# A change to a kernel

A Trainium2 kernel in raw Bass. Each change is traced through the code before it is run; then its result is given, and at the end why.

## The inputs

From the reference program:

~~~python
kernel_name = 'mk_metaformer_d1_conv_nchw256_r4_01f3b1'
~~~

The reference program's inputs, by name, type and shape:

~~~text
x: float32 [8, 64, 32, 32]
L0_conv_Wqkv: float32 [192, 64]
L0_conv_bqkv: float32 [192]
L0_conv_Wout: float32 [64, 64]
L0_conv_bout: float32 [64]
L0_ffn_Wr: float32 [64, 8]
L0_ffn_br: float32 [8]
L0_ffn_W1: float32 [8, 64, 128]
L0_ffn_b1: float32 [8, 128]
L0_ffn_W2: float32 [8, 128, 64]
L0_ffn_b2: float32 [8, 64]
L0_ffn_gamma: float32 [64]
L0_ffn_beta: float32 [64]
~~~

## The kernel

This version passes the check below. Parts that the changes do not touch are left out, as marked.

~~~python
from contextlib import ExitStack
import concourse.bass as bass
from concourse import mybir
from concourse.alu_op_type import AluOpType as ALU
F32 = mybir.dt.float32
F16 = mybir.dt.float16
BF16 = mybir.dt.bfloat16
U32 = mybir.dt.uint32
ACT = mybir.ActivationFunctionType
AX_X = mybir.AxisListType.X
P = 128
B, C, N = 8, 64, 1024
NP = B // 2
CH = N // P
G2 = 2 * CH
HALF = N // 2
HEADS = 8
D = C // HEADS
E, F = 8, 128
TOP = 2
RSQRT = 13.314428630185905
RS_A0, RS_A1, RS_A2, RS_A3 = -3.0727744284785232, 1.6324990948619877, 2.8033168883754556, 4.4108093219280375
CAPACITY = float(-(-(B * N * 5 // 4) // E))
EPS_C, EPS_T = 1e-6, 1e-5
S_U, S_W = 16.0, 64.0
_COLS = [("wT", 3 * C + E), ("wvT", C), ("woT", C), ("bk", C), ("b2T", E), ("b1T", E), ("br", E),
         ("bq", 1), ("bv", 1), ("bout", 1), ("gamma", 1), ("beta", 1)]
_CONS = [("ident", P), ("cen2", P), ("cend", P), ("mean2", 32), ("mask", C)]
_CONB = [("sel", CH * P), ("identb", P), ("cenr", C)]
def offsets(cols):
    at, out = 0, {}
    for name, n in cols:
        out[name] = (at, at + n)
        at += n
    return out, at
OFF_W, W_COLS = offsets(_COLS)
OFF_C, C_COLS = offsets(_CONS)
OFF_B, B_COLS = offsets(_CONB)
def build_program(nc, x_tok, x_cha, small, w12, consts, constb, out):
    with ExitStack() as ctx:
        def sb(name, shape, dt=F32):
            return ctx.enter_context(nc.sbuf_tensor(name, shape, dt))
        def sem(name):
            return ctx.enter_context(nc.semaphore(name))
# ... lines 45 to 48 left out
        XT = sb("XT", [P, NP, N])
        X = sb("X", [P, NP, N])
        T = sb("T", [P, NP, N])
        UT = sb("UT", [P, NP, CH, P + 2])
        U = sb("U", [P, NP, N])
        SQ = sb("SQ", [P, 2, N])
        UF = sb("UF", [P, NP, N])
        HI = sb("HI", [P, NP, N], F16)
        LO = sb("LO", [P, NP, N], F16)
        ST = sb("ST", [P, B, N], F16)
        H = sb("H", [P, 2, 2, N])
        ZS, V, OUT = U, XT, XT
        w1f = SQ[:, 0, :]
# ... lines 62 to 65 left out
        w2c = sb("w2c", [P, E * C])
# ... lines 67 to 77 left out
        A = sb("A", [P, 2, 2, C])
        B1s = sb("B1s", [P, 2, 2, C])
        MTs = sb("MTs", [P, NP, C])
        bvbd = sb("bvbd", [P, 2])
        cbs = sb("cbs", [P, B])
        RW = sb("RW", [P, 2, HALF])
        bst2 = sb("bst2", [P, NP, CH, 6])
# ... lines 85 to 91 left out
        RR = sb("RR", [3 * G2, 2, P], BF16)
        sw = sb("sw", [P, NP * P])
        wrbd = sb("wrbd", [P, 32])
        SR = sb("SR", [P, 2, 2 * P])
        brz = sb("brz", [P, 2 * P])
        ones_m = sb("ones_m", [P, P])
        rout = sb("rout", [P, 4, B * E])
# ... lines 99 to 105 left out
        iota = sb("iota", [P, E])
# ... lines 107 to 113 left out
        def w(name, p0=0, p1=P):
            a, b = OFF_W[name]
            return wsm[p0:p1, a:b]
        def cf(name, p0=0, p1=P):
            a, b = OFF_C[name]
            return cst[p0:p1, a:b]
        def cb(name, p0=0, p1=P):
            a, b = OFF_B[name]
            return cstb[p0:p1, a:b]
        def moments_of(bank):
            return bank.rearrange("p (s h q r) -> p s h q r", s=2, h=2, r=32)[:, :, :, :, 0:2]
        def by_half(ap):
            return ap.rearrange("p (q h b) -> p h q b", h=2, b=2)
        WQ, WK = slice(0, C), slice(C, 2 * C)
        pA = ctx.enter_context(nc.psum_tensor("pA", [P, N], F32))
        pB = ctx.enter_context(nc.psum_tensor("pB", [P, N], F32))
        pC = ctx.enter_context(nc.psum_tensor("pC", [P, N], F32))
        pS = ctx.enter_context(nc.psum_tensor("pS", [P, HALF], F32))
        pM = ctx.enter_context(nc.psum_tensor("pM", [P, HALF], F32))
        ut, cv, tt = pA, pC, pA
        rb = [[pB[:, HALF:N], pA[:, HALF:N]], [pS[:, :], pM[:, :]], [pC[:, 0:HALF], pC[:, HALF:N]], [pS[:, :], pM[:, :]]]
        h_ps, y_ps = [pA, pB], pC
        G1 = P + 2
        small_bank = [pS, pB]
        def pair_view(ap):
            return ap.rearrange("p (l c) -> p l c", l=2)
# ... lines 140 to 143 left out
        ps_aw = pB[:, 0:HALF]
        ps_b1, ps_mt, ps_cb = ps_p1, ps_vb, [q[:, 388:392] for q in small_bank]
        ps_w1 = [pM[:, :], pB[:, HALF:N]]
        ps_w2 = [pM[:, 0:HALF // 2], pB[:, HALF:HALF + HALF // 2]]
        ps_st, ps_sc = pM, [pS, pB]
        ps_rt3 = [q[0:3 * G2, 0:P // 2].bitcast(BF16) for q in (pS, pS, pS, pB)]
        rb3 = [[pS[:, :], pS[:, :]]] * (NP - 1) + [[pB[:, HALF:N], pA[:, HALF:N]]]
# ... lines 151 to 158 left out
        s_st = [sem(f"s_st{p}") for p in range(NP + 1)]
        s_out = [sem(f"s_out{p}") for p in range(NP)]
        names = ("ones wz iota onesm brzz brz wrz wrd w1f wcp wcv bvz bvd gram gs tb u p1 p1s s_ps sms exs a_sb b1 b1s mt mts "
                 "cbs conv t st sr w1p w1h w1l w2p w2v pow1 tt bt sc red2 pow2 rb hi lo lgm lg lr rexp1 rexp2 "
                 "half_tanh rx1 rx2 rx3 wkd top w1g "
                 "g2 b1d c2d mm1 gelu mm2 zs sq3 row3 rw3 mom3 red3 pow3 s3 rt3 rr3 rb3 vv tbeta dve pool").split()
        s = {n: sem("s_" + n) for n in names}
        block = ctx.enter_context(nc.Block())
        def split3(engine, link, b, n, src, done):
            to = slice(b, b + n)
            link(engine.tensor_copy(R3[:, to, 0, :], src))
            engine.tensor_tensor(rd[:, to, :], src, R3[:, to, 0, :], ALU.subtract)
            link(engine.tensor_tensor(R3[:, to, 1, :], src, R3[:, to, 0, :], ALU.subtract))
            engine.tensor_tensor(R3[:, to, 2, :], rd[:, to, :], R3[:, to, 1, :], ALU.subtract).then_inc(done, 1)
        def add_residual(engine, queue, p, h):
            queue.wait_ge(s["vv"], 2 * p + h + 1)
            queue.wait_ge(s["tbeta"], p + 1)
            cols = slice(h * HALF, (h + 1) * HALF)
            engine.tensor_tensor(OUT[:, p, cols], V[:, p, cols], T[:, p, cols], ALU.add).then_inc(s_fin[2 * p + h], 1)
# ... lines 178 to 211 left out
        def _(act):
# ... lines 213 to 224 left out
            def evac_gram(g):
                act.wait_ge(s["gram"], g + 1)
                nc.scalar.copy(Gs[:, g, :], ps_g[g]).then_inc(s["gs"], 1)
            def evac_u(p):
                act.wait_ge(s["tb"], p + 1)
                nc.scalar.copy(U[:, p, :], ut[:, :]).then_inc(s["u"], 1)
            def softmax_exp(g):
                act.wait_ge(s["sms"], g + 1)
                for l in range(2):
                    last = nc.scalar.activation(Ex[:, g, l, :], sm[:, g, l, :], ACT.Exp, bias=nmx[:, g, l:l + 1],
                                                accum_out=ssum[:, g, 0, l:l + 1])
                last.then_inc(s["exs"], 1)
            def evac_b1(g):
                act.wait_ge(s["b1"], g + 1)
                nc.scalar.copy(B1s[:, g, :, :], ps_b1[g]).then_inc(s["b1s"], 1)
            def evac_mt(g):
                act.wait_ge(s["mt"], g + 1)
                nc.scalar.copy(MTs[:, 2 * g:2 * g + 2, :], ps_mt[g]).then_inc(s["mts"], 1)
            def split_w1(h):
                act.wait_ge(s["w1p"], h + 1)
                src = ps_w1[h].rearrange("p (e f) -> p e f", f=F)
                e = slice(h * E // 2, (h + 1) * E // 2)
                nc.scalar.mul(w1hl[:, e, 0, :], src, S_W).then_inc(s["w1h"], 1)
                nc.scalar.mul(w1f[:, h * HALF:(h + 1) * HALF], ps_w1[h], S_W).then_inc(s["w1f"], 1)
            def evac_scores(p):
                act.wait_ge(s["st"], p + 1)
                if p >= 2:
                    act.wait_ge(s["sc"], p - 1)
                nc.scalar.copy(SR[:, p % 2, :], ps_st[:, 0:2 * P]).then_inc(s["sr"], 1)
            def round_hi(p, b):
                act.wait_ge(s_uf[2 * p + b], 1)
                cols = slice(b * HALF, (b + 1) * HALF)
                nc.scalar.copy(HI[:, p, cols], UF[:, p, cols]).then_inc(s["hi"], 1)
            def add_beta(p):
                nc.scalar.activation(T[:, p, :], T[:, p, :], ACT.Identity, bias=w("beta")).then_inc(s["tbeta"], 1)
            act.wait_ge(s["wcp"], 1)
            nc.scalar.mul(wTc[:, WQ], ps_aw[:, 0:C], D ** -0.5)
            nc.scalar.copy(wTc[:, C:3 * C], ps_aw[:, C:3 * C])
            nc.scalar.mul(bqs[:, :], w("bq"), D ** -0.5)
            nc.scalar.copy(b2c[:, :], ps_aw[:, 260:260 + E])
            act.wait_ge(s["wrz"], 1)
            for h in range(2):
                nc.scalar.copy(wrbd[h * C:(h + 1) * C, h * E:(h + 1) * E],
                               ps_aw[h * C:(h + 1) * C, 3 * C:3 * C + E]).then_inc(s["wrd"], 1)
            nc.scalar.copy(wvc[:, :], ps_aw[:, 300:300 + C]).then_inc(s["wcv"], 1)
            act.wait_ge(s["bvz"], 1)
            act.wait_ge(s_wsm, 16)
            for b in range(2):
                nc.scalar.copy(bvbd[b * C:(b + 1) * C, b:b + 1], w("bv", b * C, (b + 1) * C)).then_inc(s["bvd"], 1)
            split_w1(0)
            evac_gram(0)
            evac_u(0)
            split_w1(1)
            evac_u(1)
            evac_u(2)
            softmax_exp(0)
            evac_gram(1)
            evac_u(3)
            evac_b1(0)
            evac_mt(0)
            softmax_exp(1)
            act.wait_ge(s["w2p"], 1)
            for h in range(2):
                nc.scalar.copy(w2c[:, h * HALF // 2:(h + 1) * HALF // 2], ps_w2[h]).then_inc(s["w2v"], 1)
            evac_b1(1)
            evac_mt(1)
            for p in range(NP):
                evac_scores(p)
            round_hi(0, 0)
            act.wait_ge(s["rx1"], 1)
            nc.scalar.activation(rout[:, 2, :], rout[:, 1, :], ACT.Exp).then_inc(s["rexp1"], 1)
            round_hi(0, 1)
            nc.scalar.activation(gtab[:, :], w("bout"), ACT.Gelu)
            act.wait_ge(s["rx2"], 1)
            nc.scalar.activation(rx[:, 1, :], rx[:, 0, :], ACT.Tanh, scale=0.5).then_inc(s["rexp2"], 1)
            round_hi(1, 0)
            def half_tanh():
                act.wait_ge(s["rx3"], 1)
                nc.scalar.activation(rsm[:, 7, :], rsm[:, 6, :], ACT.Tanh, scale=0.5).then_inc(s["half_tanh"], 1)
            def first_expert(k, b):
                act.wait_ge(s["top"], 1)
                return nc.scalar.value_load(i8[0:1, b, k:k + 1], min_val=0, max_val=E - 1)
            def gelu_bias(p, k, b):
                if p == 0:
                    return w("b1T")[:, bass.ds(first_expert(k, b), 1)]
                act.wait_ge(s["b1d"], k + 1)
                return b1s[:, k, 2 * p + b:2 * p + b + 1]
# ... lines 312 to 330 left out
            def evac_rows3(p):
                act.wait_ge(s["row3"], p + 1)
                if p >= 2:
                    act.wait_ge(s["mom3"], p - 1)
                nc.scalar.copy(RW[:, p % 2, 0:HALF // 2], pM[:, 0:HALF // 2]).then_inc(s["rw3"], 1)
# ... lines 336 to 359 left out
        def _(pool):
            count = [0]
            def link(ins):
                count[0] += 1
                ins.then_inc(s["pool"], 1)
                pool.wait_ge(s["pool"], count[0])
# ... lines 366 to 368 left out
            def low(p, b):
                pool.wait_ge(s["hi"], 2 * p + b + 1)
                cols = slice(b * HALF, (b + 1) * HALF)
                nc.gpsimd.tensor_tensor(LO[:, p, cols], UF[:, p, cols], HI[:, p, cols],
                                        ALU.subtract).then_inc(s["lo"], 1)
# ... lines 374 to 379 left out
            def load_expert(p, k, b):
                return nc.gpsimd.value_load(i8[0:1, 2 * p + b, k:k + 1], min_val=0, max_val=E - 1)
            def gather_w1(p, k, b, expert):
                if p >= 2:
                    pool.wait_ge(s["mm1"], 2 * TOP * (p - 1))
                nc.gpsimd.tensor_copy(w1g[:, p % 2, k, b, :, :], w1hl[:, bass.ds(expert, 1), :, :]).then_inc(s["w1g"], 1)
# ... lines 386 to 392 left out
            def gather_w2(p, experts):
                if p >= 2:
                    pool.wait_ge(s["mm2"], TOP * (p - 1))
                for k in range(TOP):
                    for b in range(2):
                        nc.gpsimd.tensor_tensor(w2g[:, p % 2, b, k, :], w2c[:, bass.ds(experts[k][b] * C, C)],
                                                wk[:, 2 * p + b, k:k + 1].broadcast_to([P, C]),
                                                ALU.mult).then_inc(s["g2"], 1)
            nc.gpsimd.memset(wrbd[:, :], 0.0).then_inc(s["wrz"], 1)
            nc.gpsimd.memset(brz[:, :], 0.0).then_inc(s["brzz"], 1)
            nc.gpsimd.memset(ones_m[:, :], 1.0 / (S_U * N)).then_inc(s["onesm"], 1)
            for e in range(E):
                nc.gpsimd.memset(iota[:, e:e + 1], float(e)).then_inc(s["iota"], 1)
            pool.wait_ge(s_wsm, 16)
            pool.wait_ge(s["brzz"], 1)
            nc.gpsimd.tensor_copy(brz[:, :].rearrange("p (b k e) -> p b k e", b=4, e=E)[:, :, 0, :],
                                  w("br").unsqueeze(1).broadcast_to([P, 4, E])).then_inc(s["brz"], 1)
            pool.wait_ge(s["a_sb"], 1)
            low_w1(0)
            low_w1(1)
# ... lines 413 to 448 left out
        def _(dve):
            count = [0]
            def link(ins, between=None):
                count[0] += 1
                ins.then_inc(s["dve"], 1)
                if between:
                    between()
                dve.wait_ge(s["dve"], count[0])
            def rsqrt(v, m, out, done, between=None, at=0):
                y, t, q = (nwt[:, i, at:at + m] for i in range(3))
                link(nc.vector.tensor_scalar(y.bitcast(U32), v.bitcast(U32), -0.5, float(0x5F3759DF), ALU.mult,
                                             ALU.add), between)
                link(nc.vector.tensor_tensor(t, y, y, ALU.mult), between)
                link(nc.vector.tensor_tensor(t, t, v, ALU.mult), between)
                link(nc.vector.scalar_tensor_tensor(out=q, in0=t, scalar=RS_A0, in1=t, op0=ALU.add,
                                                    op1=ALU.mult), between)
                link(nc.vector.scalar_tensor_tensor(out=t, in0=q, scalar=RS_A2, in1=t, op0=ALU.add,
                                                    op1=ALU.add), between)
                link(nc.vector.scalar_tensor_tensor(out=t, in0=q, scalar=RS_A1, in1=t, op0=ALU.add,
                                                    op1=ALU.mult), between)
                nc.vector.scalar_tensor_tensor(out=out, in0=t, scalar=RS_A3, in1=y, op0=ALU.add,
                                               op1=ALU.mult).then_inc(done, 1)
            def token_stats(p, j):
                if p < 2 and j % (CH // 2) == 0:
                    dve.wait_ge(s_xh[p][j // (CH // 2)], 16)
                if p >= 2 and j == 0:
                    dve.wait_ge(s_xt[p], 16)
                return nc.vector.bn_stats(bst[:, p, j, :], XT[:, p, j * P:(j + 1) * P].rearrange("p (b c) -> p c b", b=2))
            def square_sums(st, p, n):
                return st[:, p:p + n, :, :].rearrange("p n j (h s) -> p (n j) h s", s=3)[:, :, :, 2]
            def rstd1(p, n, between=None):
                cols = slice(p * G2, (p + n) * G2)
                link(nc.vector.tensor_scalar(v1[:, cols].rearrange("p (k h) -> p k h", h=2), square_sums(bst, p, n),
                                             RSQRT / C, RSQRT * EPS_C, ALU.mult, ALU.add), between)
                rsqrt(v1[:, cols], n * G2, rt1[:, p:p + n, :].rearrange("p n k -> p (n k)"), s["pow1"], between, p * G2)
            def scale1(p):
                dve.wait_ge(s["pow1"], max(p, 1))
                for j0 in (0, CH // 2):
                    j1 = j0 + CH // 2
                    nc.vector.tensor_tensor(
                        UT[:, p, j0:j1, 1:P + 1].rearrange("p j (b c) -> p j b c", b=2),
                        XT[:, p, j0 * P:j1 * P].rearrange("p (j b c) -> p j b c", b=2, c=C),
                        rt1[:, p, 2 * j0:2 * j1].rearrange("p (j b) -> p j b", b=2).unsqueeze(3)
                        .broadcast_to([P, CH // 2, 2, C]), ALU.mult).then_inc(s_ut[p], 1)
            def att_p1(g):
                dve.wait_ge(s["p1"], g + 1)
                bk = w("bk").unsqueeze(1).broadcast_to([P, 2, C])
                link(nc.vector.scalar_tensor_tensor(out=vbs[:, g, 0, :, :], in0=bk, scalar=float(N), in1=ps_vb[g],
                                                    op0=ALU.mult, op1=ALU.add))
                for l in range(2):
                    last = nc.vector.scalar_tensor_tensor(
                        out=p1s[:, g, l, :], in0=w("bk"), scalar=Gs[:, g, l * G1:l * G1 + 1], in1=ps_p1[g][:, l, :],
                        op0=ALU.mult, op1=ALU.add)
                last.then_inc(s["p1s"], 1)
                link(nc.vector.scalar_tensor_tensor(out=vbs[:, g, 1, :, :], in0=vbs[:, g, 0, :, :],
                                                    scalar=bqs[:, 0:1],
                                                    in1=cf("mask").unsqueeze(1).broadcast_to([P, 2, C]),
                                                    op0=ALU.mult, op1=ALU.add))
            def att_scores(g):
                dve.wait_ge(s["s_ps"], g + 1)
                link(nc.vector.tensor_tensor(sm[:, g, :, :], vbs[:, g, 1, :, :], ps_s[g], ALU.add))
                nc.vector.tensor_reduce(nmx[:, g, :], sm[:, g, :, :], AX_X, ALU.max, negate=True).then_inc(s["sms"], 1)
            def att_probs(g):
                dve.wait_ge(s["exs"], g + 1)
                link(nc.vector.reciprocal(ssum[:, g, 1, :], ssum[:, g, 0, :]))
                nc.vector.tensor_tensor(A[:, g, :, :], Ex[:, g, :, :],
                                        ssum[:, g, 1, :].unsqueeze(2).broadcast_to([P, 2, C]),
                                        ALU.mult).then_inc(s["a_sb"], 1)
            def att_bias(g):
                dve.wait_ge(s["mts"], g + 1)
                nc.vector.tensor_tensor(cbs[:, 4 * g:4 * g + 4], w("bout").broadcast_to([P, 4]), ps_cb[g],
                                        ALU.add).then_inc(s["cbs"], 1)
            def residual1(p, batches=(0, 1)):
                dve.wait_ge(s["cbs"], p // 2 + 1)
                dve.wait_ge(s_x[p], 64)
                for b in batches:
                    cols, i = slice(b * HALF, (b + 1) * HALF), 2 * p + b
                    dve.wait_ge(s["conv"], i + 1)
                    nc.vector.scalar_tensor_tensor(out=T[:, p, cols], in0=cv[:, cols], scalar=cbs[:, i:i + 1],
                                                   in1=X[:, p, cols], op0=ALU.add, op1=ALU.add).then_inc(s["t"], 1)
            def turned_stats(p, b):
                dve.wait_ge(s["tt"], 2 * p + b + 1)
                for j in range(b * CH // 2, (b + 1) * CH // 2):
                    last = nc.vector.bn_stats(bst2[:, p, j, :],
                                              tt[:, j * P:(j + 1) * P].rearrange("p (h c) -> p c h", h=2))
                last.then_inc(s["bt"], 1)
            def rstd2():
                dve.wait_ge(s["bt"], 2 * NP)
                dve.wait_ge(s["pow1"], NP - 1)
                link(nc.vector.tensor_scalar(v2[:, :].rearrange("p (k h) -> p k h", h=2), square_sums(bst2, 0, NP),
                                             RSQRT / (C * S_U ** 2), RSQRT * EPS_T / S_U ** 2, ALU.mult, ALU.add))
                rsqrt(v2[:, :], NP * G2, r2[:, :, :].rearrange("p n k -> p (n k)"), s["pow2"])
            def weigh_scores(g):
                dve.wait_ge(s["sc"], 2 * g + 2)
                dve.wait_ge(s["pow2"], 1)
                for p in range(2 * g, 2 * g + 2):
                    src = ps_sc[g][:, p % 2 * 2 * P:(p % 2 + 1) * 2 * P].rearrange("p (j r) -> p j r", r=32)[:, :, 0:2 * E]
                    last = nc.vector.tensor_tensor(sw[:, p * P:(p + 1) * P].rearrange("p (j h e) -> p j h e", h=2, e=E),
                                                   src.rearrange("p j (h e) -> p j h e", h=2),
                                                   r2[:, p, :].rearrange("p (j h) -> p j h", h=2).unsqueeze(3)
                                                   .broadcast_to([P, CH, 2, E]), ALU.mult)
                last.then_inc(s["lgm"], 1)
            def read_logits(g):
                dve.wait_ge(s["lg"], g + 1)
                return nc.vector.reduce_sum(rout[:, 0, 4 * g * E:(4 * g + 4) * E].rearrange("p (b e) -> p b e", e=E),
                                            ps_lg[g][:, 0:2 * P].rearrange("p (b k e) -> p b e k", b=4, e=E),
                                            AX_X)
            def normal2(p, b):
                i = 2 * p + b
                dve.wait_ge(s["rb"], i + 1)
                cols = slice(b * HALF, (b + 1) * HALF)
                nc.vector.tensor_tensor(UF[:, p, cols], T[:, p, cols], rb[p][b], ALU.mult).then_inc(s_uf[i], 1)
            for p in range(2):
                for j in range(CH):
                    last = token_stats(p, j)
            link(last)
            rstd1(0, 2)
            scale1(0)
            scale1(1)
            for j in range(CH):
                last = token_stats(2, j)
            link(last)
            seen = [0]
            def stats_between():
                if seen[0] < CH:
                    seen.append(token_stats(3, seen[0]))
                    seen[0] += 1
            rstd1(2, 1, stats_between)
            scale1(2)
            while seen[0] < CH:
                stats_between()
            link(seen[-1])
            calls = [0]
            def attention_between():
                calls[0] += 1
                if calls[0] == 6:
                    att_p1(0)
            rstd1(3, 1, attention_between)
            scale1(3)
            att_scores(0)
            att_probs(0)
            att_p1(1)
            att_bias(0)
            att_scores(1)
            residual1(0)
            att_probs(1)
            residual1(1)
            turned_stats(0, 0)
            att_bias(1)
            turned_stats(0, 1)
            residual1(2)
            turned_stats(1, 0)
            residual1(3)
            turned_stats(1, 1)
            for p in range(2, NP):
                for b in range(2):
                    turned_stats(p, b)
            rstd2()
            weigh_scores(0)
            weigh_scores(1)
            normal2(0, 0)
            read_logits(0).then_inc(s["lr"], 1)
            link(read_logits(1))
            dve.wait_ge(s["lr"], 1)
            def be(ap):
                return ap.rearrange("p (b e) -> p b e", e=E)
            def over_e(ap):
                return ap.unsqueeze(2).broadcast_to([P, B, E])
# ... lines 617 to 629 left out
            def largest(i):
                return nc.vector.max(m8[:, i, :], rout[:, 3, i * E:(i + 1) * E])
            def indices(i):
                return nc.vector.max_index(i8[:, i, :], m8[:, i, :], rout[:, 3, i * E:(i + 1) * E])
# ... lines 634 to 709 left out
            def rows3(p):
                dve.wait_ge(s["rt3"], p + 1)
                if p >= 2:
                    dve.wait_ge(s["rb3"], 2 * (p - 1))
                nc.vector.tensor_copy(RR[:, p % 2, :], ps_rt3[p]).then_inc(s["rr3"], 1)
            def scale_z(p, h):
                dve.wait_ge(s["rb3"], 2 * p + h + 1)
                cols = slice(h * HALF, (h + 1) * HALF)
                nc.vector.tensor_tensor(V[:, p, cols], ZS[:, p, cols], rb3[p][h], ALU.mult).then_inc(s["vv"], 1)
# ... lines 719 to 739 left out
        def _(pe):
            mm = nc.tensor.matmul
            def half(ap, b):
                return ap[b * C:(b + 1) * C]
            def gram(p):
                g, l = p // 2, p % 2
                pe.wait_ge(s["ones"], 1)
                pe.wait_ge(s_ut[p], 1)
                for j in range(CH):
                    if j == CH // 2:
                        pe.wait_ge(s_ut[p], 2)
                    last = mm(ps_g[g][:, l * G1:(l + 1) * G1], UT[:, p, j, 1:P + 1], UT[:, p, j, :],
                              start=(j == 0), stop=(j == CH - 1))
                if l:
                    last.then_inc(s["gram"], 1)
            def transpose_u(p):
                pe.wait_ge(s_ut[p], 2)
                if p >= 1:
                    pe.wait_ge(s["u"], p)
                for j in range(CH):
                    last = nc.tensor.transpose(ut[:, j * P:(j + 1) * P], UT[:, p, j, 1:P + 1], cf("ident"))
                last.then_inc(s["tb"], 1)
            def att_p1(g):
                pe.wait_ge(s["gs"], g + 1)
                for l in range(2):
                    for b in range(2):
                        c0 = l * G1 + 1 + b * C
                        mm(half(ps_p1[g][:, l, :], b), half(Gs[:, g, c0:c0 + C], b), half(wTc[:, WK], b),
                           start=True, stop=True)
                        last = mm(half(ps_vb[g][:, l, :], b), half(Gs[:, g, l * G1:l * G1 + 1], b).broadcast_to([C, C]),
                                  half(wTc[:, WK], b), start=True, stop=True)
                last.then_inc(s["p1"], 1)
            def att_s(g):
                pe.wait_ge(s["p1s"], g + 1)
                for l in range(2):
                    for b in range(2):
                        last = mm(half(ps_s[g][:, l, :], b), half(wTc[:, WQ], b), half(p1s[:, g, l, :], b),
                                  start=True, stop=True)
                last.then_inc(s["s_ps"], 1)
            def att_b1(g):
                pe.wait_ge(s["a_sb"], g + 1)
                for l in range(2):
                    for b in range(2):
                        last = mm(half(ps_b1[g][:, l, :], b), half(A[:, g, l, :], b), half(w("woT"), b),
                                  start=True, stop=True)
                last.then_inc(s["b1"], 1)
            def att_mt(g):
                pe.wait_ge(s["b1s"], g + 1)
                for l in range(2):
                    for b in range(2):
                        mm(half(ps_mt[g][:, l, :], b), half(wvc[:, :], b), half(B1s[:, g, l, :], b),
                           start=True, stop=True)
                pe.wait_ge(s["bvd"], 2)
                for l in range(2):
                    for h in range(2):
                        last = mm(half(ps_cb[g][:, 2 * l:2 * l + 2], h), B1s[:, g, l, :], bvbd[:, :],
                                  start=True, stop=True)
                last.then_inc(s["mt"], 1)
            def conv(p, b):
                pe.wait_ge(s["mts"], p // 2 + 1)
                pe.wait_ge(s["u"], p + 1)
                if p >= 1:
                    pe.wait_ge(s["t"], 2 * p + b - 1)
                for h in range(2):
                    last = mm(half(cv[:, b * HALF:(b + 1) * HALF], h), half(MTs[:, p, :], b),
                              half(U[:, p, h * HALF:(h + 1) * HALF], b), start=True, stop=True)
                last.then_inc(s["conv"], 1)
            def turn_t(p, b):
                pe.wait_ge(s["t"], 2 * p + b + 1)
                if p == 0:
                    pe.wait_ge(s["u"], NP)
                else:
                    pe.wait_ge(s["bt"], 2 * p + b - 1)
                for j in range(b * CH // 2, (b + 1) * CH // 2):
                    last = nc.tensor.transpose(tt[:, j * P:(j + 1) * P], T[:, p, j * P:(j + 1) * P], cf("ident"))
                last.then_inc(s["tt"], 1)
            def scores(p):
                pe.wait_ge(s["t"], 2 * p + 2)
                if p == 0:
                    pe.wait_ge(s["wrd"], 2)
                    pe.wait_ge(s["w2v"], 2)
                else:
                    pe.wait_ge(s["sr"], p)
                for q in range(4):
                    chunks = T[:, p, :].rearrange("p (b q n) -> p q b n", b=2, q=4)[:, q]
                    last = mm(ps_st[32 * q:32 * (q + 1), 0:2 * P].rearrange("p (b n) -> p b n", b=2), wrbd[:, :], chunks,
                              start=True, stop=True)
                last.then_inc(s["st"], 1)
            def turn_scores(p):
                pe.wait_ge(s["sr"], p + 1)
                pe.wait_ge(s["cbs"], p // 2 + 1)
                pe.wait_ge(s["mts"], p // 2 + 1)
                for b in range(2):
                    at = (p % 2 * 2 + b) * P
                    last = nc.tensor.transpose(ps_sc[p // 2][:, at:at + P], SR[:, p % 2, b * P:(b + 1) * P], cf("ident"))
                last.then_inc(s["sc"], 1)
            def moment_rows(bank, k, src):
                for q in range(4):
                    last = mm(bank[32 * q:32 * (q + 1), k * 256:(k + 1) * 256], cf("mean2"),
                              src[:, q * 256:(q + 1) * 256], start=True, stop=True)
                return last
            def moment_columns(bank, n, rw, done):
                for k in range(n):
                    last = nc.tensor.transpose(bank[:, k * P:(k + 1) * P], rw[:, k * P:(k + 1) * P], cf("ident"))
                last.then_inc(done, 1)
            def turn(dst, l):
                return nc.tensor.transpose(dst, R3[:, l, :, :].rearrange("p k g -> p (k g)"), cb("identb"))
# ... lines 847 to 852 left out
            def spread2(p, b):
                pe.wait_ge(s["pow2"], 1)
                if p == 0:
                    pe.wait_ge(s["w2v"], 2)
                    pe.wait_ge(s["bt"], 2 * NP)
                elif p == 1:
                    pe.wait_ge(s["lgm"], 1)
                    pe.wait_ge(s["rx1"], 1)
                elif p == 2:
                    pe.wait_ge(s["t"], 2 * NP)
                else:
                    pe.wait_ge(s_uf[2 + b], 1)
                for k in range(CH // 2):
                    for h in range(2):
                        i = 2 * (b * CH // 2 + k) + h
                        last = mm(half(rb[p][b][:, k * P:(k + 1) * P], h), r2[:, p, i:i + 1].broadcast_to([P, C]),
                                  cf("ident"), start=True, stop=True)
                last.then_inc(s["rb"], 1)
            def bias_logits(g):
                pe.wait_ge(s["brz"], 1)
                if g == 0:
                    pe.wait_ge(s["sr"], NP)
                else:
                    pe.wait_ge(s["bt"], 2 * NP)
                mm(ps_lg[g][:, 0:2 * P], cf("ident"), brz[:, :], start=True, stop=False)
            def logits(g):
                cols = slice(2 * g * P, (2 * g + 2) * P)
                pe.wait_ge(s["lgm"], g + 1)
                pe.wait_ge(s["onesm"], 1)
                mm(ps_lg[g][:, 0:2 * P], ones_m[:, :], sw[:, cols], start=False, stop=True).then_inc(s["lg"], 1)
            def spread3(p, h):
                pe.wait_ge(s["rr3"], p + 1)
                if 2 * p + h >= 1 and p < NP - 1:
                    pe.wait_ge(s["vv"], 2 * p + h)
                spread(rb3[p][h], h * CH // 2, CH // 2, p).then_inc(s["rb3"], 1)
            def centre_w1():
                pe.wait_ge(s_w1, 32)
                pe.wait_ge(s["wcv"], 1)
                for h in range(2):
                    mm(ps_w1[h], half(cf("cend"), h), half(w12_sb[:, 0:HALF], h), start=True,
                       stop=True).then_inc(s["w1p"], 1)
            def centre_w2():
                pe.wait_ge(s_w2, 32)
                pe.wait_ge(s["w1h"], 2)
                pe.wait_ge(s["w1f"], 2)
                for e in range(E // 2):
                    for h in range(2):
                        last = mm(ps_w2[h][:, e * C:(e + 1) * C], half(w12_sb[:, HALF + e * F:HALF + (e + 1) * F], h),
                                  half(cf("cend"), h)[:, 0:C], start=True, stop=True)
                last.then_inc(s["w2p"], 1)
            def warm_up(n):
                pe.wait_ge(s["wz"], 1)
                for _ in range(n):
                    mm(pM[:, :], wz[:, 0:P], wz[:, :], start=True, stop=True)
# ... lines 907 to 914 left out
            last.then_inc(s["wcp"], 1)
            warm_up(5)
            gram(0)
            centre_w1()
            gram(1)
            transpose_u(0)
            att_p1(0)
            transpose_u(1)
            gram(2)
            att_s(0)
            transpose_u(2)
            gram(3)
            transpose_u(3)
            att_b1(0)
            att_p1(1)
            att_mt(0)
            att_s(1)
            conv(0, 0)
            conv(0, 1)
            centre_w2()
            conv(1, 0)
            conv(1, 1)
            att_b1(1)
            turn_t(0, 0)
            att_mt(1)
            turn_t(0, 1)
            conv(2, 0)
            conv(2, 1)
            turn_t(1, 0)
            scores(0)
            conv(3, 0)
            turn_t(1, 1)
            conv(3, 1)
            turn_scores(0)
            scores(1)
            turn_t(2, 0)
            turn_t(2, 1)
            turn_scores(1)
            scores(2)
            turn_t(3, 0)
            turn_t(3, 1)
            turn_scores(2)
            scores(3)
            turn_scores(3)
# ... lines 959 to 961 left out
            logits(0)
            logits(1)
            spread2(0, 1)
            for b in range(2):
                spread2(1, b)
            for b in range(2):
                spread2(2, b)
            pe.wait_ge(s["w1h"], 2)
            pe.wait_ge(s["w1l"], 2)
            def first_up(b):
                pe.wait_ge(s["top"], 1)
# ... lines 973 to 1015 left out
            def keep_awake_at_end(n):
                for _ in range(n):
                    mm(h_ps[0][:, 0:HALF], cb("identb"), cb("sel")[:, 0:HALF], start=True, stop=True)
# ... lines 1019 to 1026 left out
            def columns3(p):
                pe.wait_ge(s["rw3"], p + 1)
                moment_columns(pM, 2, RW[:, p % 2, :], s["mom3"])
            def turn3(p):
                pe.wait_ge(s["s3"], p + 1)
                if 1 <= p < NP - 1:
                    pe.wait_ge(s["vv"], 2 * p)
                turn(ps_rt3[p], p % 2).then_inc(s["rt3"], 1)
# ... lines 1035 to 1074 left out
def kernel(x, L0_conv_Wqkv, L0_conv_bqkv, L0_conv_Wout, L0_conv_bout, L0_ffn_Wr, L0_ffn_br, L0_ffn_W1, L0_ffn_b1,
# ... lines 1076 to 1080 left out
    def twice(a):
        a = np.asarray(a)
        return np.concatenate([a, a], axis=0)
    def rows(a):
        return np.broadcast_to(np.asarray(a)[None, :], (P, a.shape[0]))
# ... lines 1086 to 1123 left out
    args = [nc.dram_tensor(n, a.shape, mybir.dt.from_np(a.dtype), kind="ExternalInput").ap()
            for n, a in arrays.items()]
    args.append(nc.dram_tensor("out_dram", (P, NP, N), F32, kind="ExternalOutput").ap())
# ... lines 1127 to 1131 left out
~~~

## The check

Each version is built for the chip and then run in the instruction-level simulator with its race detector on. The run must end, and the outputs must be finite and agree with the reference within bounds. A version can fail by a data race, a semaphore race, a deadlock, NaN or inf, wrong values, a read of memory that it has not written, or a refusal by the build. The simulator fills memory that was never written with NaN and refuses most reads of bytes that still belong to an earlier tile.

## Change 1, to the kernel above

~~~diff
--- before.py
+++ after.py
@@ -92,6 +92,8 @@
         RR = sb("RR", [3 * G2, 2, P], BF16)
         sw = sb("sw", [P, NP * P])
         wrbd = sb("wrbd", [P, 32])
+        sqbd = sb("sqbd", [P, 32])
+        msq = sb("msq", [P, 2 * G2])
         SR = sb("SR", [P, 2, 2 * P])
         brz = sb("brz", [P, 2 * P])
         ones_m = sb("ones_m", [P, P])
@@ -120,6 +122,9 @@
         def cb(name, p0=0, p1=P):
             a, b = OFF_B[name]
             return cstb[p0:p1, a:b]
+        def moments(i):
+            src = small_bank[0][:, 0:HALF].rearrange("p (g r) -> p g r", r=32)
+            return src[:, :, 2 * E + 2 * i:2 * E + 2 * i + 2]
         def moments_of(bank):
             return bank.rearrange("p (s h q r) -> p s h q r", s=2, h=2, r=32)[:, :, :, :, 0:2]
         def by_half(ap):
@@ -130,7 +135,8 @@
         pC = ctx.enter_context(nc.psum_tensor("pC", [P, N], F32))
         pS = ctx.enter_context(nc.psum_tensor("pS", [P, HALF], F32))
         pM = ctx.enter_context(nc.psum_tensor("pM", [P, HALF], F32))
-        ut, cv, tt = pA, pC, pA
+        ut, tt = pA, pA
+        cv = [[pC[:, 0:HALF], pC[:, HALF:N]], [pS[:, :], pB[:, HALF:N]]] * 2
         rb = [[pB[:, HALF:N], pA[:, HALF:N]], [pS[:, :], pM[:, :]], [pC[:, 0:HALF], pC[:, HALF:N]], [pS[:, :], pM[:, :]]]
         h_ps, y_ps = [pA, pB], pC
         G1 = P + 2
@@ -144,7 +150,7 @@
         ps_aw = pB[:, 0:HALF]
         ps_b1, ps_mt, ps_cb = ps_p1, ps_vb, [q[:, 388:392] for q in small_bank]
         ps_w1 = [pM[:, :], pB[:, HALF:N]]
-        ps_w2 = [pM[:, 0:HALF // 2], pB[:, HALF:HALF + HALF // 2]]
+        ps_w2 = [pC[:, 0:HALF // 2], pC[:, HALF:HALF + HALF // 2]]
         ps_st, ps_sc = pM, [pS, pB]
         ps_rt3 = [q[0:3 * G2, 0:P // 2].bitcast(BF16) for q in (pS, pS, pS, pB)]
         rb3 = [[pS[:, :], pS[:, :]]] * (NP - 1) + [[pB[:, HALF:N], pA[:, HALF:N]]]
@@ -159,7 +165,7 @@
         s_st = [sem(f"s_st{p}") for p in range(NP + 1)]
         s_out = [sem(f"s_out{p}") for p in range(NP)]
         names = ("ones wz iota onesm brzz brz wrz wrd w1f wcp wcv bvz bvd gram gs tb u p1 p1s s_ps sms exs a_sb b1 b1s mt mts "
-                 "cbs conv t st sr w1p w1h w1l w2p w2v pow1 tt bt sc red2 pow2 rb hi lo lgm lg lr rexp1 rexp2 "
+                 "cbs conv t sq2 sqz msq st sr w1p w1h w1l w2p w2v pow1 tt bt sc red2 pow2 rb hi lo lgm lg lr rexp1 rexp2 "
                  "half_tanh rx1 rx2 rx3 wkd top w1g "
                  "g2 b1d c2d mm1 gelu mm2 zs sq3 row3 rw3 mom3 red3 pow3 s3 rt3 rr3 rb3 vv tbeta dve pool").split()
         s = {n: sem("s_" + n) for n in names}
@@ -251,6 +257,14 @@
                 if p >= 2:
                     act.wait_ge(s["sc"], p - 1)
                 nc.scalar.copy(SR[:, p % 2, :], ps_st[:, 0:2 * P]).then_inc(s["sr"], 1)
+            def square_means():
+                act.wait_ge(s["sc"], 2)
+                nc.scalar.activation(msq[:, :].rearrange("p (g h) -> p g h", h=2), moments(0),
+                                     ACT.Square).then_inc(s["msq"], 1)
+            def square_t(p, b):
+                act.wait_ge(s["t"], 2 * p + b + 1)
+                cols = slice(b * HALF, (b + 1) * HALF)
+                nc.scalar.activation(UF[:, p, cols], T[:, p, cols], ACT.Square).then_inc(s["sq2"], 1)
             def round_hi(p, b):
                 act.wait_ge(s_uf[2 * p + b], 1)
                 cols = slice(b * HALF, (b + 1) * HALF)
@@ -262,7 +276,7 @@
             nc.scalar.copy(wTc[:, C:3 * C], ps_aw[:, C:3 * C])
             nc.scalar.mul(bqs[:, :], w("bq"), D ** -0.5)
             nc.scalar.copy(b2c[:, :], ps_aw[:, 260:260 + E])
-            act.wait_ge(s["wrz"], 1)
+            act.wait_ge(s["sqz"], 1)
             for h in range(2):
                 nc.scalar.copy(wrbd[h * C:(h + 1) * C, h * E:(h + 1) * E],
                                ps_aw[h * C:(h + 1) * C, 3 * C:3 * C + E]).then_inc(s["wrd"], 1)
@@ -271,29 +285,36 @@
             act.wait_ge(s_wsm, 16)
             for b in range(2):
                 nc.scalar.copy(bvbd[b * C:(b + 1) * C, b:b + 1], w("bv", b * C, (b + 1) * C)).then_inc(s["bvd"], 1)
+            evac_u(0)
+            evac_gram(0)
             split_w1(0)
-            evac_gram(0)
-            evac_u(0)
+            evac_u(1)
             split_w1(1)
-            evac_u(1)
-            evac_u(2)
             softmax_exp(0)
             evac_gram(1)
-            evac_u(3)
+            evac_u(2)
             evac_b1(0)
             evac_mt(0)
             softmax_exp(1)
-            act.wait_ge(s["w2p"], 1)
-            for h in range(2):
-                nc.scalar.copy(w2c[:, h * HALF // 2:(h + 1) * HALF // 2], ps_w2[h]).then_inc(s["w2v"], 1)
+            evac_u(3)
             evac_b1(1)
+            square_t(0, 0)
             evac_mt(1)
-            for p in range(NP):
-                evac_scores(p)
+            square_t(0, 1)
+            for b in range(2):
+                square_t(1, b)
+            evac_scores(0)
+            evac_scores(1)
+            square_means()
+            evac_scores(2)
+            evac_scores(3)
             round_hi(0, 0)
             act.wait_ge(s["rx1"], 1)
             nc.scalar.activation(rout[:, 2, :], rout[:, 1, :], ACT.Exp).then_inc(s["rexp1"], 1)
             round_hi(0, 1)
+            act.wait_ge(s["w2p"], 1)
+            for h in range(2):
+                nc.scalar.copy(w2c[:, h * HALF // 2:(h + 1) * HALF // 2], ps_w2[h]).then_inc(s["w2v"], 1)
             nc.scalar.activation(gtab[:, :], w("bout"), ACT.Gelu)
             act.wait_ge(s["rx2"], 1)
             nc.scalar.activation(rx[:, 1, :], rx[:, 0, :], ACT.Tanh, scale=0.5).then_inc(s["rexp2"], 1)
@@ -398,11 +419,18 @@
                         nc.gpsimd.tensor_tensor(w2g[:, p % 2, b, k, :], w2c[:, bass.ds(experts[k][b] * C, C)],
                                                 wk[:, 2 * p + b, k:k + 1].broadcast_to([P, C]),
                                                 ALU.mult).then_inc(s["g2"], 1)
-            nc.gpsimd.memset(wrbd[:, :], 0.0).then_inc(s["wrz"], 1)
+            nc.gpsimd.memset(wrbd[:, :], 0.0).then_inc(s["sqz"], 1)
+            nc.gpsimd.memset(sqbd[:, :], 0.0).then_inc(s["sqz"], 1)
             nc.gpsimd.memset(brz[:, :], 0.0).then_inc(s["brzz"], 1)
             nc.gpsimd.memset(ones_m[:, :], 1.0 / (S_U * N)).then_inc(s["onesm"], 1)
             for e in range(E):
                 nc.gpsimd.memset(iota[:, e:e + 1], float(e)).then_inc(s["iota"], 1)
+            pool.wait_ge(s["sqz"], 2)
+            pool.wait_ge(s["iota"], E)
+            for h in range(2):
+                nc.gpsimd.memset(wrbd[h * C:(h + 1) * C, 2 * E + h:2 * E + h + 1], C ** -0.5).then_inc(s["wrz"], 1)
+                nc.gpsimd.memset(sqbd[h * C:(h + 1) * C, 2 * E + 2 + h:2 * E + 3 + h], 1.0).then_inc(s["wrz"], 1)
+                pool.wait_ge(s["wrz"], 2 * h + 2)
             pool.wait_ge(s_wsm, 16)
             pool.wait_ge(s["brzz"], 1)
             nc.gpsimd.tensor_copy(brz[:, :].rearrange("p (b k e) -> p b k e", b=4, e=E)[:, :, 0, :],
@@ -482,7 +510,7 @@
                                              RSQRT / C, RSQRT * EPS_C, ALU.mult, ALU.add), between)
                 rsqrt(v1[:, cols], n * G2, rt1[:, p:p + n, :].rearrange("p n k -> p (n k)"), s["pow1"], between, p * G2)
             def scale1(p):
-                dve.wait_ge(s["pow1"], max(p, 1))
+                dve.wait_ge(s["pow1"], p // 2 + 1)
                 for j0 in (0, CH // 2):
                     j1 = j0 + CH // 2
                     nc.vector.tensor_tensor(
@@ -524,17 +552,22 @@
                 for b in batches:
                     cols, i = slice(b * HALF, (b + 1) * HALF), 2 * p + b
                     dve.wait_ge(s["conv"], i + 1)
-                    nc.vector.scalar_tensor_tensor(out=T[:, p, cols], in0=cv[:, cols], scalar=cbs[:, i:i + 1],
+                    nc.vector.scalar_tensor_tensor(out=T[:, p, cols], in0=cv[p][b], scalar=cbs[:, i:i + 1],
                                                    in1=X[:, p, cols], op0=ALU.add, op1=ALU.add).then_inc(s["t"], 1)
             def turned_stats(p, b):
-                dve.wait_ge(s["tt"], 2 * p + b + 1)
+                dve.wait_ge(s["tt"], 2 * (p - NP // 2) + b + 1)
                 for j in range(b * CH // 2, (b + 1) * CH // 2):
                     last = nc.vector.bn_stats(bst2[:, p, j, :],
                                               tt[:, j * P:(j + 1) * P].rearrange("p (h c) -> p c h", h=2))
                 last.then_inc(s["bt"], 1)
+            def squared_stats():
+                dve.wait_ge(s["sc"], 2)
+                dve.wait_ge(s["msq"], 1)
+                nc.vector.tensor_tensor(square_sums(bst2, 0, 2), moments(1), msq[:, :].rearrange("p (g h) -> p g h", h=2),
+                                        ALU.subtract).then_inc(s["bt"], 1)
             def rstd2():
-                dve.wait_ge(s["bt"], 2 * NP)
-                dve.wait_ge(s["pow1"], NP - 1)
+                dve.wait_ge(s["bt"], NP + 1)
+                dve.wait_ge(s["pow1"], NP // 2)
                 link(nc.vector.tensor_scalar(v2[:, :].rearrange("p (k h) -> p k h", h=2), square_sums(bst2, 0, NP),
                                              RSQRT / (C * S_U ** 2), RSQRT * EPS_T / S_U ** 2, ALU.mult, ALU.add))
                 rsqrt(v2[:, :], NP * G2, r2[:, :, :].rearrange("p n k -> p (n k)"), s["pow2"])
@@ -565,44 +598,30 @@
             rstd1(0, 2)
             scale1(0)
             scale1(1)
-            for j in range(CH):
-                last = token_stats(2, j)
+            for p in range(2, NP):
+                for j in range(CH):
+                    last = token_stats(p, j)
             link(last)
-            seen = [0]
-            def stats_between():
-                if seen[0] < CH:
-                    seen.append(token_stats(3, seen[0]))
-                    seen[0] += 1
-            rstd1(2, 1, stats_between)
+            rstd1(2, 2)
             scale1(2)
-            while seen[0] < CH:
-                stats_between()
-            link(seen[-1])
-            calls = [0]
-            def attention_between():
-                calls[0] += 1
-                if calls[0] == 6:
-                    att_p1(0)
-            rstd1(3, 1, attention_between)
+            att_p1(0)
             scale1(3)
             att_scores(0)
             att_probs(0)
             att_p1(1)
+            att_scores(1)
             att_bias(0)
-            att_scores(1)
+            att_probs(1)
             residual1(0)
-            att_probs(1)
             residual1(1)
-            turned_stats(0, 0)
             att_bias(1)
-            turned_stats(0, 1)
             residual1(2)
-            turned_stats(1, 0)
             residual1(3)
-            turned_stats(1, 1)
-            for p in range(2, NP):
-                for b in range(2):
-                    turned_stats(p, b)
+            turned_stats(2, 0)
+            turned_stats(2, 1)
+            turned_stats(3, 0)
+            squared_stats()
+            turned_stats(3, 1)
             rstd2()
             weigh_scores(0)
             weigh_scores(1)
@@ -798,18 +817,20 @@
             def conv(p, b):
                 pe.wait_ge(s["mts"], p // 2 + 1)
                 pe.wait_ge(s["u"], p + 1)
-                if p >= 1:
-                    pe.wait_ge(s["t"], 2 * p + b - 1)
+                if p == 1:
+                    pe.wait_ge(s["cbs"], 1)
+                elif p >= 2:
+                    pe.wait_ge(s["t"], 2 * (p - 2) + b + 1)
                 for h in range(2):
-                    last = mm(half(cv[:, b * HALF:(b + 1) * HALF], h), half(MTs[:, p, :], b),
+                    last = mm(half(cv[p][b], h), half(MTs[:, p, :], b),
                               half(U[:, p, h * HALF:(h + 1) * HALF], b), start=True, stop=True)
                 last.then_inc(s["conv"], 1)
             def turn_t(p, b):
                 pe.wait_ge(s["t"], 2 * p + b + 1)
-                if p == 0:
+                if p == NP // 2:
                     pe.wait_ge(s["u"], NP)
                 else:
-                    pe.wait_ge(s["bt"], 2 * p + b - 1)
+                    pe.wait_ge(s["bt"], b + 1)
                 for j in range(b * CH // 2, (b + 1) * CH // 2):
                     last = nc.tensor.transpose(tt[:, j * P:(j + 1) * P], T[:, p, j * P:(j + 1) * P], cf("ident"))
                 last.then_inc(s["tt"], 1)
@@ -817,18 +838,29 @@
                 pe.wait_ge(s["t"], 2 * p + 2)
                 if p == 0:
                     pe.wait_ge(s["wrd"], 2)
-                    pe.wait_ge(s["w2v"], 2)
+                    pe.wait_ge(s["wrz"], 4)
+                    pe.wait_ge(s["w1f"], 2)
                 else:
                     pe.wait_ge(s["sr"], p)
                 for q in range(4):
                     chunks = T[:, p, :].rearrange("p (b q n) -> p q b n", b=2, q=4)[:, q]
                     last = mm(ps_st[32 * q:32 * (q + 1), 0:2 * P].rearrange("p (b n) -> p b n", b=2), wrbd[:, :], chunks,
-                              start=True, stop=True)
+                              start=True, stop=(p >= NP // 2))
+                if p >= NP // 2:
+                    last.then_inc(s["st"], 1)
+            def squares(p):
+                pe.wait_ge(s["sq2"], 2 * p + 2)
+                for q in range(4):
+                    chunks = UF[:, p, :].rearrange("p (b q n) -> p q b n", b=2, q=4)[:, q]
+                    last = mm(ps_st[32 * q:32 * (q + 1), 0:2 * P].rearrange("p (b n) -> p b n", b=2), sqbd[:, :], chunks,
+                              start=False, stop=True)
                 last.then_inc(s["st"], 1)
             def turn_scores(p):
                 pe.wait_ge(s["sr"], p + 1)
                 pe.wait_ge(s["cbs"], p // 2 + 1)
                 pe.wait_ge(s["mts"], p // 2 + 1)
+                if p == 0:
+                    pe.wait_ge(s["t"], 2 * NP - 1)
                 for b in range(2):
                     at = (p % 2 * 2 + b) * P
                     last = nc.tensor.transpose(ps_sc[p // 2][:, at:at + P], SR[:, p % 2, b * P:(b + 1) * P], cf("ident"))
@@ -853,13 +885,13 @@
             def spread2(p, b):
                 pe.wait_ge(s["pow2"], 1)
                 if p == 0:
-                    pe.wait_ge(s["w2v"], 2)
-                    pe.wait_ge(s["bt"], 2 * NP)
+                    pe.wait_ge(s["t"], 2 * NP)
+                    pe.wait_ge(s["bt"], NP + 1)
                 elif p == 1:
                     pe.wait_ge(s["lgm"], 1)
                     pe.wait_ge(s["rx1"], 1)
                 elif p == 2:
-                    pe.wait_ge(s["t"], 2 * NP)
+                    pe.wait_ge(s["w2v"], 2)
                 else:
                     pe.wait_ge(s_uf[2 + b], 1)
                 for k in range(CH // 2):
@@ -873,7 +905,7 @@
                 if g == 0:
                     pe.wait_ge(s["sr"], NP)
                 else:
-                    pe.wait_ge(s["bt"], 2 * NP)
+                    pe.wait_ge(s["bt"], NP + 1)
                 mm(ps_lg[g][:, 0:2 * P], cf("ident"), brz[:, :], start=True, stop=False)
             def logits(g):
                 cols = slice(2 * g * P, (2 * g + 2) * P)
@@ -893,8 +925,7 @@
                        stop=True).then_inc(s["w1p"], 1)
             def centre_w2():
                 pe.wait_ge(s_w2, 32)
-                pe.wait_ge(s["w1h"], 2)
-                pe.wait_ge(s["w1f"], 2)
+                pe.wait_ge(s["t"], 2 * NP - 2)
                 for e in range(E // 2):
                     for h in range(2):
                         last = mm(ps_w2[h][:, e * C:(e + 1) * C], half(w12_sb[:, HALF + e * F:HALF + (e + 1) * F], h),
@@ -915,44 +946,41 @@
             last.then_inc(s["wcp"], 1)
             warm_up(5)
             gram(0)
+            transpose_u(0)
+            gram(1)
             centre_w1()
-            gram(1)
-            transpose_u(0)
             att_p1(0)
             transpose_u(1)
             gram(2)
             att_s(0)
+            gram(3)
             transpose_u(2)
-            gram(3)
+            att_p1(1)
+            att_b1(0)
+            att_s(1)
+            att_mt(0)
             transpose_u(3)
-            att_b1(0)
-            att_p1(1)
-            att_mt(0)
-            att_s(1)
-            conv(0, 0)
-            conv(0, 1)
-            centre_w2()
-            conv(1, 0)
-            conv(1, 1)
+            for b in range(2):
+                conv(0, b)
             att_b1(1)
-            turn_t(0, 0)
+            for b in range(2):
+                conv(1, b)
             att_mt(1)
-            turn_t(0, 1)
-            conv(2, 0)
-            conv(2, 1)
-            turn_t(1, 0)
             scores(0)
-            conv(3, 0)
-            turn_t(1, 1)
-            conv(3, 1)
-            turn_scores(0)
+            for b in range(2):
+                conv(2, b)
+            squares(0)
+            for b in range(2):
+                conv(3, b)
             scores(1)
             turn_t(2, 0)
+            squares(1)
             turn_t(2, 1)
+            turn_scores(0)
+            turn_t(3, 0)
             turn_scores(1)
+            turn_t(3, 1)
             scores(2)
-            turn_t(3, 0)
-            turn_t(3, 1)
             turn_scores(2)
             scores(3)
             turn_scores(3)
@@ -962,6 +990,7 @@
             logits(0)
             logits(1)
             spread2(0, 1)
+            centre_w2()
             for b in range(2):
                 spread2(1, b)
             for b in range(2):
~~~

### Trace

1. Hunks, in order.
 - New SBUF `sqbd` [P,32] and `msq` [P,32] (256 bytes per partition together). New view `moments(i)` over pS.
 - `cv` becomes a table: p=0,2 use the pC halves; p=1,3 use pS and the upper half of pB. `ps_w2` moves to pC.
 - Semaphores `sq2`, `sqz`, `msq` are added.
 - ACT: `square_means` and `square_t` are added; the wait on `wrz` becomes `sqz`; the order changes; the `w2c` copies move after `round_hi(0, 1)`.
 - Pool: both matrices are zeroed, then two columns of each are set.
 - DVE: `rstd1(2, 2)` replaces two calls; `turned_stats` runs only for p=2,3; `squared_stats` is added; counts on `bt`, `tt` and `pow1` change.
 - PE: waits change in `conv`, `turn_t`, `scores`, `turn_scores`, `spread2`, `bias_logits` and `centre_w2`; `squares` is added; the order changes.

2. Do the Pool writes collide with ACT in `wrbd`? ACT writes columns h*8 to h*8+7, so 0..15. Pool sets columns 16 and 17 of `wrbd`, and 18 and 19 of `sqbd`. ACT waits `sqz` at 1 and Pool waits it at 2. The first `sqz` increment is the `wrbd` memset. The Trainium skill describes each Q7 core as strict FIFO, with an instruction complete only when all eight cores are done, so the `sqbd` memset cannot complete first. `wrz` reaches 2 and then 4, and `scores(0)` waits `wrz` 4 and `wrd` 2. Memsets starting at partition 64 span 64 partitions. Closed by `pool.wait_ge(s["sqz"], 2)`.

3. Is the new variance the same number? `scores` puts sum/sqrt(64) in rows 16 and 17 of each quadrant; `squares` adds the sums of squares in rows 18 and 19. The transpose puts row r of quadrant q at column (p*2+b)*128 + q*32 + r, so g = 8p + 4b + q = 8p + j. `square_sums(bst2, 0, 2)` is [P,16,2] in order (n j), h, the same order. The value is sumsq - sum²/64, that is 64 times the variance, which is the M2 field that bn_stats left at s=2. Other `bst2` fields for p=0,1 stay unwritten, but `rstd2` reads only `square_sums`. `weigh_scores` still takes rows 0..15.

4. Does `start=False` find the right written bits? `scores(0)` uses `start=True` on each 32-row quadrant of pM, setting bits on columns 0..255. PE then issues `conv(2, b)` into pC, then `squares(0)`. For p=1, only `turn_t(2, 0)` into pA intervenes. No other `first_mm` touches pM, so the addition holds. `st` is incremented once per p: by `squares` for p=0,1 and by `scores` for p=2,3. `scores(1)` waits `sr` 1, so pM has been evacuated.

5. pS and upper pB under `conv(1)` and `conv(3)`. pS holds the group 0 attention results. `conv(1, 0)` waits `cbs` 1, from `att_bias(0)`, which stands after `att_p1(0)`, `att_scores(0)` and `att_probs(0)` on DVE; `mts` 1 covers the ACT readers `evac_b1(0)` and `evac_mt(0)`. Upper pB held `ps_w1[1]`; `split_w1(1)` now follows `evac_u(1)`, so `u` 2 alone would not cover it, but `evac_mt(0)` is later on ACT and `mts` 1 does. `conv(3, b)` waits `t` at 3+b, the residual that read the same slot. `turn_scores(0)` waits `t` 7, so `residual1(3)` has read pS.

6. pC: `conv(2, b)` waits `t` b+1. `centre_w2` waits `t` 6, when both halves of `conv(2)` have been read. `spread2(2, b)` waits `w2v` 2. `spread2(0, b)` uses upper pB and upper pA and waits `t` 8 and `bt` 5. pM in `scores(0)` waits `w1f` 2, which covers the first `split_w1`. Each replaced wait has a counterpart for the buffer now used there.

7. pA: `turn_t(2, b)` waits `u` 4; `turn_t(3, b)` waits `bt` b+1. DVE increments `bt` as (2,0)=1, (2,1)=2, (3,0)=3, squares=4, (3,1)=5. Thus `NP + 1` = 5 is the full count. `tt` waits are 1..4. `pow1` gets two increments; `scale1` waits 1,1,2,2 and `rstd2` waits 2.

8. Do ACT and DVE read pS at once? `squared_stats` waits `sc` 2 and `msq` 1, so `square_means` has finished. PE next writes pS in `spread2(1, 0)`, after `lgm` 1, which DVE raises later.

9. Deadlock, early part.
 - PE `att_p1(0)` needs `gs` 1. ACT does `evac_u(0)` (`tb` 1, already issued) and then `evac_gram(0)`.
 - PE `gram(3)` needs `scale1(3)`, behind DVE `att_p1(0)`, whose `p1` 1 is earlier on PE.
 - ACT `evac_u(2)` needs `tb` 3, after `softmax_exp(0)` and `evac_gram(1)`; PE reaches `transpose_u(2)` with only `u` 2.
 - PE `att_mt(0)` needs `b1s` 1, which follows `evac_u(2)`. `transpose_u(3)` needs `u` 3. ACT `evac_u(3)` follows `softmax_exp(1)`, whose `sms` 2 needs PE `att_s(1)`, already issued.

10. Deadlock, later part.
 - ACT `square_t(0, 0)` needs `t` 1 from `conv(0, 0)`; `evac_mt(1)` needs PE `att_mt(1)`, before `scores(0)`.
 - PE `squares(0)` needs `sq2` 2; `conv(3)` needs `t` 4 at most; `scores(1)` needs `sr` 1, after `square_t(1, b)`, which needs `t` 4. None waits on later PE work.
 - ACT `square_means` needs `sc` 2; PE `turn_scores(1)` needs `sr` 2. DVE `squared_stats` follows `turned_stats(3, 0)`; PE `turn_t(3, 1)` needs only `bt` 2.
 - ACT waits `w2p` after `round_hi(0, 1)`, which needs `spread2(0, 1)`, immediately before `centre_w2` on PE. No cycle appears.

11. `UF` now carries squares. `normal2(0, 0)` overwrites them after `rb` 1, and PE issues `spread2` after `squares`; the Trainium skill states that matmuls complete in program order. Is `UF` an alias of `w12_sb`, which `centre_w2` now reads late? The definition of `w12_sb` is left out, so that cannot be settled; no printed line suggests it.

12. Does Pool read `w2c` before its later write? `gather_w2` also reads `wk`. The two ACT tanh steps come after the `w2c` copies on ACT. If `wk` derives from them, as the order suggests, its wait covers `w2c`; the chain itself is left out. `transpose_u(0)` now precedes `centre_w1`'s wait on `s_w1`, so its need of `cf("ident")` rests on the omitted weight setup; `s_w2` has the same 32 without constants, so `s_w1` is unlikely to have been what guarded them.

13. Weighing: printed waits cover each moved bank, every count sums correctly, and no cycle was found. The riskiest new access is `conv(1, b)` into pS and upper pB, closed by `pe.wait_ge(s["cbs"], 1)` together with `pe.wait_ge(s["mts"], p // 2 + 1)`. Residual risk lies in omitted aliases and waits. The forecast is a pass.

Verdict before the run: it passes the check (chance of passing: 80 in 100).

### Result

The version passed the check. It also gave the right result on a Trainium2 chip.

## Why change 1 passed

A near version failed with a data race:

~~~text
RaceCondition: Serialization hazard (Pool instruction with Q7 core 0 writing SBUF partitions 64-79 then Pool instruction with Q7 core 4 writing SBUF partitions 64-79): the earlier instruction is Pool instruction #13 and engine Pool is only synchronized with Pool instructions through #9 when the current instruction issues; two Q7 cores both reading, or both writing, the same 16 SBUF partitions at the same time can corrupt data and hang the Pool engine (seen on trn2 hardware). Make the Pool engine wait for the earlier instruction's completion before it issues the current one.
Earlier instruction:
[cut]
~~~

From that version to this one:

~~~diff
--- before.py
+++ after.py
@@ -422,12 +422,14 @@
             nc.gpsimd.memset(wrbd[:, :], 0.0).then_inc(s["sqz"], 1)
             nc.gpsimd.memset(sqbd[:, :], 0.0).then_inc(s["sqz"], 1)
-            pool.wait_ge(s["sqz"], 2)
-            for h in range(2):
-                nc.gpsimd.memset(wrbd[h * C:(h + 1) * C, 2 * E + h:2 * E + h + 1], C ** -0.5).then_inc(s["wrz"], 1)
-                nc.gpsimd.memset(sqbd[h * C:(h + 1) * C, 2 * E + 2 + h:2 * E + 3 + h], 1.0).then_inc(s["wrz"], 1)
             nc.gpsimd.memset(brz[:, :], 0.0).then_inc(s["brzz"], 1)
             nc.gpsimd.memset(ones_m[:, :], 1.0 / (S_U * N)).then_inc(s["onesm"], 1)
             for e in range(E):
                 nc.gpsimd.memset(iota[:, e:e + 1], float(e)).then_inc(s["iota"], 1)
+            pool.wait_ge(s["sqz"], 2)
+            pool.wait_ge(s["iota"], E)
+            for h in range(2):
+                nc.gpsimd.memset(wrbd[h * C:(h + 1) * C, 2 * E + h:2 * E + h + 1], C ** -0.5).then_inc(s["wrz"], 1)
+                nc.gpsimd.memset(sqbd[h * C:(h + 1) * C, 2 * E + 2 + h:2 * E + 3 + h], 1.0).then_inc(s["wrz"], 1)
+                pool.wait_ge(s["wrz"], 2 * h + 2)
             pool.wait_ge(s_wsm, 16)
             pool.wait_ge(s["brzz"], 1)
~~~

The place that could most easily have broken is Pool's new pair of half-partition memsets, `h * C:(h + 1) * C`. Q7 cores are counted from the operand's start partition. For `h = 1` the start is 64, so core 0 writes partitions 64-79; in a memset of `brz[:, :]`, core 4 writes them.

The near version ran the `h` loop straight after `pool.wait_ge(s["sqz"], 2)` and followed it with the memsets of `brz`, `ones_m` and `iota`, with no wait between. Its message says core 0 wrote 64-79 in instruction #13, then core 4 wrote 64-79, with Pool synchronized only through #9. The pair is likely the `h = 1` memset of `sqbd` and the memset of `brz`; the second instruction's text is cut.

This version puts the full-partition memsets first. `pool.wait_ge(s["iota"], E)` closes their core-4 writes before core 0 reaches partition 64. `pool.wait_ge(s["wrz"], 2 * h + 2)` is 4 on the last trip, closing the loop before the `brz` tensor_copy. Within one `h`, both memsets use the same core for the same partitions.

The deciding rule comes from the message: overlapping writes by different Q7 cores to 16 partitions need a completion wait. The Trainium skill agrees that consecutive Pool instructions are no barrier between cores. This version also ran correctly on the chip.

The trace in hindsight. The forecast was right. Steps 3 to 10 carried it; the deciding Pool waits were not tested.
Step 2, "Closed by `pool.wait_ge(s["sqz"], 2)`": too narrow. That wait orders the new memsets after the two zeroing memsets, and the near version holds that line and still races; the `iota` and `wrz` waits close the rest.
Step 9, "with only `u` 2": `transpose_u(2)` also waits `s_ut[2]` at 2.
Step 10, "needs only `bt` 2": `turn_t(3, 1)` also waits `t` 8. Neither makes a cycle.
Steps 11 and 12 rest on left-out lines and guesses about `w12_sb`, `wk` and `s_w1`. Step 8's "next writes pS" rests on the unprinted `ps_lg`. The pass shows no fault from these doubts in the simulator, and the chip result was right.

To carry over. When a change adds Pool instructions starting at a nonzero partition, map the Q7 cores from that start and check for a completion wait on both sides against Pool instructions in which other cores also read, or also write, the same 16 partitions.
